# A change to a kernel

A Trainium2 kernel in raw Bass. Each change is traced through the code before it is run; then its result is given, and at the end why.

## The inputs

From the reference program:

~~~python
kernel_name = 'mk_metaformer_d1_conv_nhwc512_r4_652646'
~~~

The reference program's inputs, by name, type and shape:

~~~text
x: float32 [1, 32, 128, 128]
L0_conv_z2: float32 [1, 32, 128, 128]
L0_conv_z3: float32 [1, 32, 128, 128]
L0_conv_ln1_w: float32 [32]
L0_conv_ln1_b: float32 [32]
L0_conv_ln2_w: float32 [32]
L0_conv_ln2_b: float32 [32]
L0_conv_ln3_w: float32 [32]
L0_conv_ln3_b: float32 [32]
L0_conv_ln5_w: float32 [32]
L0_conv_ln5_b: float32 [32]
L0_conv_l1_w: float32 [32, 32]
L0_conv_l1_b: float32 [32]
L0_conv_l2_w: float32 [32, 32]
L0_conv_l2_b: float32 [32]
L0_conv_l3_w: float32 [32, 32]
L0_conv_l3_b: float32 [32]
L0_conv_l4_w: float32 [32, 32]
L0_conv_l4_b: float32 [32]
L0_conv_l5_w: float32 [32, 32]
L0_conv_l5_b: float32 [32]
L0_conv_g1_w: float32 [32, 32]
L0_conv_g1_b: float32 [32]
L0_conv_g2_w: float32 [32, 32]
L0_conv_g2_b: float32 [32]
L0_conv_g3_w: float32 [32, 32]
L0_conv_g3_b: float32 [32]
L0_conv_g4_w: float32 [32, 32]
L0_conv_g4_b: float32 [32]
L0_conv_g5_w: float32 [32, 32]
L0_conv_g5_b: float32 [32]
L0_ffn_W_g: float32 [128, 8]
L0_ffn_w1: float32 [8, 128, 512]
L0_ffn_b1: float32 [8, 512]
L0_ffn_w2: float32 [8, 512, 128]
L0_ffn_b2: float32 [8, 128]
~~~

## The kernel

This version passes the check below. Parts that the changes do not touch are left out, as marked.

~~~python
from contextlib import ExitStack
import concourse.bass as bass
from concourse import mybir
ALU = mybir.AluOpType
ACT = mybir.ActivationFunctionType
F32 = mybir.dt.float32
BF16 = mybir.dt.bfloat16
I32 = mybir.dt.int32
AX = mybir.AxisListType
P = 128
C = 32
Q = P // C
CH = P // Q
NCH = 4
SLOTS = 10
NA = 9
GROUPS = [(0, 5), (5, 7), (7, 9), (9, 10)]
E_ = 8
F = 512
K_ = F // P
TOP = 2
HALF = C + E_ - 2
TILES = 2 * HALF
RING = 8
SIDE = 8
ROW = P + SIDE
WIDE = P + ROW
RS_, BIAS_, P_LO, P_HI, TO_B, TO_OUT = range(6)
NOWHERE = 8000
EPS_C, EPS = 1e-6, 1e-5
def build(nc, x, z2, z3, conv_w, conv_b, ln_p, W_g, w1, b1, w2, b2, out):
    with ExitStack() as ctx:
        def sb(name, shape, dt=F32):
            return ctx.enter_context(nc.sbuf_tensor(name, shape, dt))
        def sem(name):
            return ctx.enter_context(nc.semaphore(name))
        bank = [ctx.enter_context(nc.psum_tensor(f"bank{i}", [P, 512], F32)) for i in range(8)]
        XR = sb("XR", [P, C, ROW])
        X = XR[:, :, SIDE:ROW]
        XRi = XR[:].rearrange("p c w -> p (c w)").bitcast(I32).rearrange("p (c w) -> p c w", c=C)
        Z23 = sb("Z23", [P, 2, C, P])
        Z2, Z3 = Z23[:, 0], Z23[:, 1]
        ZA = sb("ZA", [P, C, P])
        ZB = sb("ZB", [P, C, P])
        ZD = sb("ZD", [P, P, C])
        p2T = sb("p2T", [P, C, P])
        p3T = sb("p3T", [P, C, P])
        z12, z13 = Z2, Z3
        R = sb("R", [P, SLOTS, Q, C])
        RS = sb("RS", [P, SLOTS, Q, C])
        lnp = sb("lnp", [P, 4, 2])
        lnb = sb("lnb", [P, 96])
        braw = sb("braw", [96, C])
        BD = sb("BD", [P, NA, Q, C])
        ldif = sb("ldif", [P, 3])
        blkd = sb("blkd", [P, 3, P])
        ZDf = ZD[:].rearrange("p a b -> p (a b)")
        bsum = ZDf[0:96, 0:P]
        bhi = ZDf[0:96, 2048:2048 + P // 2].bitcast(BF16)
        bmid = ZDf[0:96, 3072:3072 + P // 2].bitcast(BF16)
        BB = sb("BB", [96, P], BF16)
        pick3 = sb("pick3", [96, P], BF16)
        ident = sb("ident", [P, P])
        blk = sb("blk", [P, P])
        cen = sb("cen", [P, P])
        sq = sb("sq", [P, 2, 512])
        sd = sb("sd", [P, 2, 512])
        rn = sb("rn", [P, 2, 512])
        sg = sb("sg", [P, 2, 256])
        epsc = sb("epsc", [P, 1])
        onec = sb("onec", [P, 1])
        bn = sb("bn", [P, C, 6])
        st = sb("st", [P, 8, C])
        mu = sb("mu", [P, P])
        var = sb("var", [P, P])
        rsd = sb("rsd", [P, P])
        sig5 = ZA[:].rearrange("p a b -> p (a b)").rearrange("p (j c) -> p j c", c=C)
        Zt = ZB[:].rearrange("p a b -> p (a b)").rearrange("p (j c) -> p j c", c=C)
        T5 = p2T
        elu_b = p3T[:].rearrange("p a b -> p (a b)")[:, 0:2048].rearrange("p (k n f) -> p k n f", k=2, n=2)
        um, ue = elu_b[:, 0], elu_b[:, 1]
        Z1_ACT = 24
        PIECES = 2
        NZ = 16
        cen_bank = [0, 1, 4, 5, 6, 7]
        proj_bank = [6, 7, 4, 5]
        BIASES = [(5, 7, 6, 0), (7, 9, 6, 256), (9, 10, 7, 0), (4, 5, 7, 128), (0, 4, 5, 0)]
        NORM = [1, 2, 3, 0, 0]
        w1s = Z2.rearrange("p c j -> p (c j)")
        w2s = Z3.rearrange("p c j -> p (c j)")
        b1r = sb("b1r", [E_ * K_, P])
        b1T = sb("b1T", [P, E_ * K_])
        b2s = sb("b2s", [P, E_ * P])
        XT = p2T
        BH = p3T[:].rearrange("p a b -> p (a b)").bitcast(BF16)[:, 0:P * C].rearrange("p (r n) -> p r n", n=C)
        AW = sb("AW", [P, 2, HALF, C], BF16)
        count_r = ZDf.bitcast(BF16)[:, 0:P * C].rearrange("p (r n) -> p r n", n=C)
        wg = sb("wg", [P, E_])
        wg_cen = sb("wg_cen", [P, 32])
        lgT = sb("lgT", [P, 2, 4 * P])
        mean_p = sb("mean_p", [P, P])
        ZAf = ZA[:].rearrange("p a b -> p (a b)")
        rt = ZAf.rearrange("p (k n) -> p k n", k=8)
        te = ZB[:].rearrange("p a b -> p (a b)")[:, 0:TILES * E_].rearrange("p (t e) -> p t e", e=E_)
        rs_ = sb("rs_", [P, 14, C])
        pp = sb("pp", [P, 6, C])
# ... lines 107 to 134 left out
        xrows = nc.dram_tensor("xrows", (C * P + 1, ROW), F32)
        brows = nc.dram_tensor("brows", (HALF * P, WIDE), F32)
        g_in = [sem(f"g_in{i}") for i in range(RING)]
        b_in = [sem(f"b_in{i}") for i in range(RING)]
        sct = [sem(f"sct{i}") for i in range(RING)]
        s = {n: sem(n) for n in (
            "w_in xr_out tbn tst trs wg_in wg_sum wg_set xl_bias txl txlc wgz lgt lgc lgx rt_ dd ds rex es ep2 pg p_set side_set blank_set blank_out wk rank vmm aw_set ve idx_set te_set cst b1_in b1_turned b1_set count_set "
            "ftx fxn fxc fw1 fm1 fad fge fm2 fyb fy").split()}
        s |= {n: sem(n) for n in (
            "ones_set r_zero diag_in lnp_in braw_in bd_in x_in z2a_in z2b_in z3_in "
            "consts lnb_set bd_set bias_mm bsum_set b_step bb_set rs_set mh_set "
            "cenz sqz varz lnz rnz zn z_one z_plus "
            "pr2 sg2 gate2 pr3 sg3 gate3 "
            "xbn xst xrs z1 z1a z1_bias amu acen asq avar ars anorm "
            "t1 t1c t1d pra sga gata g5mm g5s tz tzc tzd ein einc "
            "t5 t5c t5d cen5 sq5 var5 ln5 rn5 norm5 pr5 u5 um5 ue5 y5 x2 out_done").split()}
        block = ctx.enter_context(nc.Block())
        x_v = x.rearrange("a c i j -> i (a c) j")
        out_rows = out.rearrange("a c i j -> (a c i) j")
        def rsqrt(act, out, v, ready, count, done, before):
            act.wait_ge(s[ready], count)
            act.activation(out, v, ACT.Ln).then_inc(s[done], 1)
            act.wait_ge(s[done], before + 1)
            act.activation(out, out, ACT.Exp, scale=-0.5).then_inc(s[done], 1)
        def z1(eng, a, b, signal):
            eng.wait_ge(s["xrs"], 2)
            for c in range(a, b):
                eng.tensor_scalar(ZA[:, c, :], X[:, c, :], st[:, 2, c:c + 1], st[:, 6, c:c + 1],
                                  ALU.subtract, ALU.mult).then_inc(s[signal], 1)
        T5_DVE = (1, 4)
        def t5_copied(eng, n):
            by_dve = sum(t <= n for t in T5_DVE)
            if n in T5_DVE:
                eng.wait_ge(s["t5d"], by_dve)
            else:
                eng.wait_ge(s["t5c"], n + 1 - by_dve)
        def elu_exp(act, n):
            act.wait_ge(s["um5"], n + 1)
            if n >= 2:
                act.wait_ge(s["y5"], n - 1)
            act.activation(ue[:, n % 2, :], um[:, n % 2, :], ACT.Exp).then_inc(s["ue5"], 1)
        def elu_add(dve, n):
            U = sig5[:, 16 * n:16 * n + 16, :].rearrange("p j c -> p (j c)")
            dve.wait_ge(s["ue5"], n + 1)
            dve.scalar_tensor_tensor(U, ue[:, n % 2, :], -1.0, U, ALU.add, ALU.max).then_inc(s["y5"], 1)
        def x_add(pool, n):
            pool.wait_ge(s["y5"], n + 1)
            xs = X[:, :, 16 * n:16 * n + 16].rearrange("p c j -> p j c")
            pool.tensor_tensor(xs, xs, sig5[:, 16 * n:16 * n + 16, :], ALU.add).then_inc(s["x2"], 1)
        def row_stats(dve, eps, tag, base):
            me, mo, ve, vo = bn[:, :, 1], bn[:, :, 4], bn[:, :, 2], bn[:, :, 5]
            dve.tensor_tensor(st[:, 0, :], me, mo, ALU.add).then_inc(s[tag], 1)
            dve.tensor_tensor(st[:, 1, :], me, mo, ALU.subtract).then_inc(s[tag], 1)
            dve.tensor_tensor(st[:, 3, :], ve, vo, ALU.add).then_inc(s[tag], 1)
            dve.wait_ge(s[tag], base + 3)
            dve.tensor_scalar(st[:, 2, :], st[:, 0, :], 0.5, None, ALU.mult)
            dve.scalar_tensor_tensor(st[:, 4, :], st[:, 1, :], 0.25, st[:, 1, :], ALU.mult, ALU.mult)\
                .then_inc(s[tag], 1)
            dve.tensor_scalar(st[:, 7, :], st[:, 3, :], 1.0 / P, eps, ALU.mult, ALU.add).then_inc(s[tag], 1)
            dve.wait_ge(s[tag], base + 5)
            dve.tensor_tensor(st[:, 5, :], st[:, 7, :], st[:, 4, :], ALU.add).then_inc(s[tag], 1)
        def past(eng, signal, n):
            if n > 0:
                eng.wait_ge(signal, n)
        def load_experts(eng, expert_of, quad):
            _, vals = nc.values_load_multi_w_load_instructions(
                tile_e[0:1, 4 * quad:4 * quad + 4], engines=(eng.engine,), min_val=0, max_val=E_ - 1,
                skip_runtime_bounds_check_because="the table's entries are a count of 0 to 8, cut at 7")
            expert_of[quad] = vals
        def tiles(eng, expert_of, *stages):
            for first in (0, HALF):
                for t in range(first - 3, first + HALF):
                    for quad in range(TILES // 4):
                        if quad not in expert_of and 4 * quad <= t + 3 < 4 * quad + 4:
                            load_experts(eng, expert_of, quad)
                    for stage, ahead in stages:
                        if first <= t + ahead < first + HALF:
                            stage(t + ahead)
        def reused(t):
            return 16 * (t // RING)
        def busy_work(pe, n):
            for _ in range(n):
                pe.matmul(bank[3][:, :], blk[:], RS[:, 0:4].rearrange("p s q c -> p (s q c)"), start=True, stop=True)
        def logits(pe, h):
            pe.wait_ge(s["txlc"], 4 * h + 4)
            for g in range(4):
                c = 16 * h + 4 * g
                mm = pe.matmul(bank[6 + h][32 * g:32 * g + 32, :], wg_cen[:],
                               XT[:, c:c + 4, :].rearrange("p c i -> p (c i)"), start=True, stop=True)
            mm.then_inc(s["lgt"], 1)
        def logits_turned(pe, h):
            pe.wait_ge(s["lgc"], h + 1)
            for v in range(4):
                mm = pe.transpose(bank[1 + h][:, v * P:(v + 1) * P], lgT[:, h, v * P:(v + 1) * P], ident[:])
            mm.then_inc(s["lgx"], 1)
        @block.sync
        def _(sp):
            for h in range(0, C, C // 2):
                for q in range(Q):
                    sp.dma_start(Z2[q * C:(q + 1) * C, h:h + C // 2, :], z2[0, :, q * C + h:q * C + h + C // 2, :])\
                        .then_inc(s["z2b_in" if h else "z2a_in"], 16)
            sp.wait_ge(s["r_zero"], 2)
            for q in range(Q):
# ... lines 238 to 247 left out
            sp.dma_start(b1r[:], b1.rearrange("e (k f) -> (e k) f", k=K_)).then_inc(s["b1_in"], 16)
            sp.dma_start(wg[:], W_g).then_inc(s["wg_in"], 16)
            sp.dma_start(b2s[:], b2.rearrange("e h -> (e h)").partition_broadcast(P)).then_inc(s["w_in"], 16)
            sp.wait_ge(s["blank_set"], 3)
            sp.dma_start(brows.ap().rearrange("(t p) w -> p t w", p=P),
                         blank[:].unsqueeze(1).to_broadcast([P, HALF, WIDE])).then_inc(s["blank_out"], 16)
            sp.dma_start(xrows.ap()[C * P:C * P + 1, :], blank[0:1, P:WIDE]).then_inc(s["blank_out"], 16)
            sp.wait_ge(s["ein"], 8)
            sp.dma_start(w1s.rearrange("p (e f) -> p e f", e=E_), w1.rearrange("e h f -> h e f")).then_inc(s["w_in"], 16)
            sp.dma_start(w2s.rearrange("p (e k h) -> p e k h", e=E_, h=P), w2.rearrange("e (k p) h -> p e k h", p=P))\
# ... lines 258 to 273 left out
        def _(pool):
# ... lines 275 to 297 left out
            pool.wait_ge(s["b_step"], 1)
            pool.tensor_tensor(bsum, bsum, bhi[:], ALU.subtract).then_inc(s["b_step"], 1)
            pool.wait_ge(s["b_step"], 2)
            pool.tensor_copy(bmid[:], bsum).then_inc(s["b_step"], 1)
            pool.wait_ge(s["b_step"], 3)
            pool.tensor_tensor(bsum, bsum, bmid[:], ALU.subtract).then_inc(s["b_step"], 1)
            pool.wait_ge(s["z_one"], 1)
            for g in range(NZ):
# ... lines 306 to 308 left out
            for k in range(NCH):
                d = slice(k * CH, (k + 1) * CH)
                pool.wait_ge(s["amu"], 2 * k + 2)
                pool.tensor_tensor(ZA[:, :, d], ZA[:, :, d], mu[:, d].unsqueeze(1).to_broadcast([P, C, CH]),
                                   ALU.subtract).then_inc(s["acen"], 1)
            pool.wait_ge(s["acen"], NCH)
            pool.wait_ge(s["ars"], 2)
# ... lines 316 to 320 left out
            for n in range(7):
                x_add(pool, n)
            pool.wait_ge(s["ein"], 8)
            pool.iota(count_r, pattern=[[1, P], [0, C]], base=0, channel_multiplier=0, **imp)\
                .then_inc(s["count_set"], 1)
# ... lines 326 to 341 left out
            def gather(t):
                if t >= RING:
                    pool.wait_ge(sct[t % RING], reused(t))
                pool.indirect_dma_start(out=ring[:, t % RING, P:WIDE], out_offset=None, in_=xrows.ap(),
                                        in_offset=bass.IndirectOffsetOnAxis(ap=idx[:, t:t + 1], axis=0))\
                    .then_inc(g_in[t % RING], 16)
            def scatter(t):
                pool.wait_ge(s["fy"], t + 1)
                if t < HALF:
                    pool.indirect_dma_start(
                        out=brows.ap(), in_=ring[:, t % RING, :], in_offset=None,
                        out_offset=bass.IndirectOffsetOnAxis(ap=ringi[:, t % RING, P + TO_B:P + TO_B + 1], axis=0),
                        bounds_check=HALF * P - 1, oob_is_err=False).then_inc(sct[t % RING], 16)
                else:
                    pool.indirect_dma_start(
                        out=out_rows, in_=ring[:, t % RING, ROW:WIDE], in_offset=None,
                        out_offset=bass.IndirectOffsetOnAxis(ap=ringi[:, t % RING, P + TO_OUT:P + TO_OUT + 1], axis=0),
                        bounds_check=C * P - 1, oob_is_err=False).then_inc(sct[t % RING], 16)
# ... lines 360 to 369 left out
        def _(pe):
            def centre(g):
                pe.wait_ge(s["z2a_in" if g < 4 else "z2b_in" if g < 8 else "z3_in"], 64)
                if g == 3:
                    pe.wait_ge(s["bsum_set"], 1)
                    pe.wait_ge(s["rs_set"], 5)
                if g >= 6:
                    pe.wait_ge(s["zn"], g - 5)
                pe.matmul(bank[cen_bank[g % 6]][:, :], cen[:], Z23[:, g // 8, 4 * (g % 8):4 * (g % 8) + 4, :]
                          .rearrange("p i j -> p (i j)"), start=True, stop=True).then_inc(s["cenz"], 1)
            pe.wait_ge(s["consts"], 1)
            centre(0)
# ... lines 382 to 385 left out
            for n, (a, b, bk, col) in enumerate(BIASES):
                rows, lhsT = (96, lnb[:]) if n == 2 else (P, blkd[:, NORM[n], :])
                pe.matmul(bank[bk][0:rows, col:col + (b - a) * P], lhsT,
                          R[:, a:b].rearrange("p s q c -> p (s q c)"), start=True, stop=True).then_inc(s["bias_mm"], 1)
            for g in range(NZ):
                if 0 < g < NZ - 2:
# ... lines 392 to 397 left out
            def proj(z, tag, a, m, before):
                if before + m >= 4:
                    pe.wait_ge(s["gate2"], min(16, before + m - 3))
                    if before + m - 3 > 16:
                        pe.wait_ge(s["gate3"], before + m - 3 - 16)
                if before + m < 4:
                    pe.wait_ge(s["zn"], (11, 12, 15, 16)[m])
                pe.wait_ge(s["z_plus"], before // 2 + m // 2 + 1)
                pe.wait_ge(s["rs_set"], 6)
                o = bank[proj_bank[m % 4]]
                for h in range(2):
                    mm = pe.matmul(o[:, 256 * h:256 * h + 256], z[:, 2 * m + h, :],
                                   RS[:, a:a + 2].rearrange("p s q c -> p (s q c)"), start=True, stop=True)
                mm.then_inc(s["pr" + tag], 1)
            for m in range(16):
                proj(Z2, "2", 5, m, 0)
            for m in range(16):
                proj(Z3, "3", 7, m, 16)
            def t1(k):
                pe.wait_ge(s["anorm"], k + 1)
                for h in range(2):
                    n = 2 * k + h
                    if n >= 2:
                        pe.wait_ge(s["t1c" if n % 2 == 0 else "t1d"], n // 2)
                    for v in range(4):
                        j0 = (4 * n + v) * 4
                        mm = pe.transpose(bank[n % 2][:, v * P:(v + 1) * P],
                                          ZD[:, j0:j0 + 4, :].rearrange("p j c -> p (j c)"), ident[:])
                    mm.then_inc(s["t1"], 1)
            for k in range(NCH):
                t1(k)
            pe.wait_ge(s["b1_in"], 16)
            pe.wait_ge(s["t1c"], 4)
            pe.transpose(bank[0][:, 0:E_ * K_], b1r[:], ident[0:E_ * K_, 0:E_ * K_]).then_inc(s["b1_turned"], 1)
            pe.wait_ge(s["wg_in"], 16)
            pe.wait_ge(s["t1d"], 4)
            pe.matmul(bank[1][:, 0:E_], mean_p[:], wg[:], start=True, stop=True).then_inc(s["wg_sum"], 1)
            for n in range(C):
                pe.wait_ge(s["t1c" if n // 4 % 2 == 0 else "t1d"], n // 8 + 1)
                if n >= 4:
                    pe.wait_ge(s["gata"], n - 3)
                else:
                    pe.wait_ge(s["gate3"], 13 + n)
                pe.wait_ge(s["rs_set"], 6)
                pe.matmul(bank[proj_bank[n % 4]][:, :], ZB[:, n, :], RS[:, 0:4].rearrange("p s q c -> p (s q c)"),
                          start=True, stop=True).then_inc(s["pra"], 1)
                g = n // 4
                if n % 4 == 0:
                    if g >= 2:
                        pe.wait_ge(s["g5s"], g - 1)
                mm = pe.matmul(bank[2 + g % 2][:, (n % 4) * P:(n % 4 + 1) * P], ZB[:, n, :],
                               RS[:, 4].rearrange("p q c -> p (q c)"), start=True, stop=True)
                if n % 4 == 3:
                    mm.then_inc(s["g5mm"], 1)
            pe.wait_ge(s["gata"], C)
            for n in range(-2, 8):
                if n < 6:
                    t = n + 2
                    if t >= 2:
                        pe.wait_ge(s["tzc" if t % 2 == 0 else "tzd"], t // 2)
                    else:
                        pe.wait_ge(s["b1_set"], 1)
                        pe.wait_ge(s["wg_set"], 1)
                    for v in range(4):
                        mm = pe.transpose(bank[t % 2][:, v * P:(v + 1) * P], z13[:, 4 * t + v, :], ident[:])
                    mm.then_inc(s["tz"], 1)
                if n >= 0:
                    pe.wait_ge(s["tzc" if n % 2 == 0 else "tzd"], n // 2 + 1)
                    if n >= 4:
                        pe.wait_ge(s["einc"], n - 3)
                    for v in range(4):
                        c = 4 * n + v
                        o = bank[4 + n % 4][:, v * P:(v + 1) * P]
                        pe.matmul(o, p2T[:, c, :], z12[:, c, :], start=True, stop=False)
                        mm = pe.matmul(o, ZDf[:, c * P:(c + 1) * P], p3T[:, c, :], start=False, stop=True)
                    mm.then_inc(s["ein"], 1)
            def t5(n):
                if n:
                    t5_copied(pe, n - 1)
                else:
                    pe.wait_ge(s["einc"], 8)
                for v in range(4):
                    mm = pe.transpose(bank[0][:, v * P:(v + 1) * P],
                                      Zt[:, 16 * n + 4 * v:16 * n + 4 * v + 4, :].rearrange("p j c -> p (j c)"),
                                      ident[:])
                mm.then_inc(s["t5"], 1)
            def centre5(n):
                t5_copied(pe, n)
                if n >= 3:
                    pe.wait_ge(s["norm5"], n - 2)
                pe.matmul(bank[1 + n % 3][:, :], cen[:], T5[:, 4 * n:4 * n + 4, :].rearrange("p a b -> p (a b)"),
                          start=True, stop=True).then_inc(s["cen5"], 1)
            def var5(n):
                pe.wait_ge(s["sq5"], n + 1)
                if n >= 2:
                    pe.wait_ge(s["ln5"], n - 1)
                pe.matmul(bank[4 + n % 2][:, :], blk[:], sq[:, n % 2, :], start=True, stop=True).then_inc(s["var5"], 1)
            def proj5(n):
                pe.wait_ge(s["norm5"], n + 1)
                if n >= 2:
                    pe.wait_ge(s["u5"], n - 1)
                o = bank[6 + n % 2]
                pe.wait_ge(s["bb_set"], 3)
                pe.matmul(o[:, :], pick3[:], BB[:, :].unsqueeze(1).to_broadcast([96, 4, P]),
                          start=True, stop=False)
                for v in range(4):
                    mm = pe.matmul(o[:, v * P:(v + 1) * P], T5[:, 4 * n + v, :], RS[:, 9].rearrange("p q c -> p (q c)"),
                                   start=False, stop=(v == 3))
                mm.then_inc(s["pr5"], 1)
            for n in range(-2, 9):
                for stage, ahead in ((t5, 2), (centre5, 1), (var5, 0), (proj5, -1)):
# ... lines 509 to 511 left out
            for n in range(8):
# ... lines 513 to 515 left out
                for v in range(4):
                    mm = pe.transpose(bank[4 + n % 2][:, v * P:(v + 1) * P], X[:, 4 * n + v, :], ident[:])
                mm.then_inc(s["txl"], 1)
                if n == 5:
                    logits(pe, 0)
# ... lines 521 to 528 left out
            for n in range(C):
# ... lines 530 to 533 left out
                mm = pe.matmul(bank[0][:, 0:2 * HALF], BH[:, :, n], AW[:, :, :, n].rearrange("p a t -> p (a t)"),
                               start=(n == 0), stop=(n == C - 1))
            mm.then_inc(s["ve"], 1)
            pe.wait_ge(s["te_set"], 4)
            expert_of = {}
            def x_turn(t):
                if t < HALF:
                    pe.wait_ge(s["fxn"], t + 1)
                else:
                    pe.wait_ge(b_in[t % RING], 16 * ((t - HALF) // RING + 1))
                past(pe, s["fxc"], t - 1)
                pe.transpose(bank[t % 2][:, 0:P], ring[:, t % RING, 0:P], ident[:]).then_inc(s["ftx"], 1)
            def up(n):
                pe.wait_ge(s["fxc"], n + 1)
                past(pe, s["fad"], n - 1)
                pe.wait_ge(s["fw1"], n + 1)
                for k in range(K_):
                    mm = pe.matmul(bank[2 + n % 2][:, k * P:(k + 1) * P], w1t[:, n % 2, k * P:(k + 1) * P],
                                   xgT[:, n % 2, :], start=True, stop=True)
                mm.then_inc(s["fm1"], 1)
            def down(n):
                e = expert_of[n // 4][n % 4]
                pe.wait_ge(s["fge"], n + 1)
                past(pe, s["fyb"], n - 1)
                for k in range(K_):
                    mm = pe.matmul(bank[6 + n % 2][:, 0:P], hg[:, n % 2, k * P:(k + 1) * P],
                                   w2s[:, bass.ds(e * F + k * P, P)], start=(k == 0), stop=(k == K_ - 1))
                mm.then_inc(s["fm2"], 1)
            tiles(pe, expert_of, (x_turn, 2), (up, 1), (down, 0))
        @block.scalar
        def _(act):
            act.preload_act_table_set("natural_log_exp_and_others")
            act.wait_ge(s["mh_set"], 7)
            def square(g):
                act.wait_ge(s["cenz"], g + 1)
                if g >= 2:
                    act.wait_ge(s["varz"], g - 1)
                act.activation(sq[:, g % 2, :], bank[cen_bank[g % 6]][:, :], ACT.Square).then_inc(s["sqz"], 1)
# ... lines 572 to 578 left out
                act.activation(sd[:, g % 2, :], bank[2 + g % 2][:, :], ACT.Ln, bias=epsc[:, 0:1])\
                    .then_inc(s["lnz"], 1)
                act.wait_ge(s["lnz"], g + 1)
                act.activation(rn[:, g % 2, :], sd[:, g % 2, :], ACT.Exp, scale=-0.5).then_inc(s["rnz"], 1)
                if g == 10:
                    rsqrt(act, st[:, 6, :], st[:, 5, :], "xst", 6, "xrs", 0)
            def sigma(tag, m, before):
                act.wait_ge(s["pr" + tag], m + 1)
                if m >= 2:
                    act.wait_ge(s["gate" + tag], m - 1)
                elif before:
                    act.wait_ge(s["gate2"], 15 + m)
                act.activation(sg[:, m % 2, :].rearrange("p (h n) -> p h n", h=2),
                               bank[proj_bank[m % 4]][:].rearrange("p (h t n) -> p h t n", h=2, t=2)[:, :, 1, :],
                               ACT.Sigmoid).then_inc(s["sg" + tag], 1)
            def t1_copy(n):
                act.wait_ge(s["t1"], n + 1)
                act.activation(ZB[:, 4 * n:4 * n + 4, :].rearrange("p a b -> p (a b)"), bank[n % 2][:, :], ACT.Copy,
                               bias=1.0)\
                    .then_inc(s["t1c"], 1)
            for m in range(16):
                sigma("2", m, 0)
                if m < (C - Z1_ACT) // 2:
                    act.wait_ge(s["z1_bias"], 1)
                    for c in range(Z1_ACT + 2 * m, Z1_ACT + 2 * m + 2):
                        act.activation(ZA[:, c, :], X[:, c, :], ACT.Identity, scale=st[:, 6, c:c + 1],
                                       bias=st[:, 4, c:c + 1]).then_inc(s["z1a"], 1)
                if m in (6, 8, 10, 12):
                    k = m // 2 - 3
                    act.wait_ge(s["acen"], k + 1)
                    act.activation(ZB[:].rearrange("p a b -> p (a b)")[:, k * CH * C:(k + 1) * CH * C],
                                   ZA[:, :, k * CH:(k + 1) * CH].rearrange("p c j -> p j c"), ACT.Square)\
                        .then_inc(s["asq"], 1)
            for m in range(16):
                sigma("3", m, 16)
                if m == 0:
                    act.preload_act_table_set("natural_log_exp_and_others")
                    rsqrt(act, rsd[:], var[:], "avar", 8, "ars", 0)
            for n in range(0, 8, 2):
                t1_copy(n)
            act.wait_ge(s["b1_turned"], 1)
            act.activation(b1T[:], bank[0][:, 0:E_ * K_], ACT.Copy).then_inc(s["b1_set"], 1)
            for n in range(C):
                act.wait_ge(s["pra"], n + 1)
                if n >= 2:
                    act.wait_ge(s["gata"], n - 1)
                else:
                    act.wait_ge(s["gate3"], 15 + n)
                act.activation(sg[:, n % 2, :].rearrange("p (h n) -> p h n", h=2),
                               bank[proj_bank[n % 4]][:].rearrange("p (h t n) -> p h t n", h=2, t=2)[:, :, 1, :],
                               ACT.Sigmoid).then_inc(s["sga"], 1)
                if n % 4 == 3:
                    g = n // 4
                    act.wait_ge(s["g5mm"], g + 1)
                    act.activation(sig5[:, 16 * g:16 * g + 16, :].rearrange("p j c -> p (j c)"),
                                   bank[2 + g % 2][:, :], ACT.Sigmoid).then_inc(s["g5s"], 1)
            def tz_copy(n):
                act.wait_ge(s["tz"], n + 1)
                act.activation(ZDf[:, 512 * n:512 * n + 512], bank[n % 2][:, :], ACT.Copy).then_inc(s["tzc"], 1)
            def z_copy(n):
                act.wait_ge(s["ein"], n + 1)
                act.activation(Zt[:, :, 4 * n:4 * n + 4].rearrange("p j c -> p c j"),
                               bank[4 + n % 4][:, :].rearrange("p (c j) -> p c j", c=4), ACT.Copy).then_inc(s["einc"], 1)
            for n in range(-2, 8):
                if n < 6 and n % 2 == 0:
                    tz_copy(n + 2)
                if n >= 0:
                    z_copy(n)
            def t5_copy(n):
                if n in T5_DVE:
                    return
                act.wait_ge(s["t5"], n + 1)
                act.activation(T5[:, 4 * n:4 * n + 4, :].rearrange("p a b -> p (a b)"), bank[0][:, :],
                               ACT.Copy).then_inc(s["t5c"], 1)
            def square5(n):
                act.wait_ge(s["cen5"], n + 1)
                if n >= 2:
                    act.wait_ge(s["var5"], n - 1)
                act.activation(sq[:, n % 2, :], bank[1 + n % 3][:, :], ACT.Square).then_inc(s["sq5"], 1)
            def rsqrt5(n):
                act.wait_ge(s["var5"], n + 1)
                if n >= 2:
                    act.wait_ge(s["norm5"], n - 1)
                act.activation(sd[:, n % 2, :], bank[4 + n % 2][:, :], ACT.Ln, bias=epsc[:, 0:1]).then_inc(s["ln5"], 1)
                act.wait_ge(s["ln5"], n + 1)
                act.activation(rn[:, n % 2, :], sd[:, n % 2, :], ACT.Exp, scale=-0.5).then_inc(s["rn5"], 1)
# ... lines 665 to 671 left out
            def logits_copy(h):
                act.wait_ge(s["lgt"], h + 1)
                act.activation(lgT[:, h, :], bank[6 + h][:, :], ACT.Copy).then_inc(s["lgc"], 1)
# ... lines 675 to 695 left out
            def gelu(n):
                act.wait_ge(s["fad"], n + 1)
                past(act, s["fm2"], n - 1)
                act.activation(hg[:, n % 2, :], hs[:, n % 2, :], ACT.Gelu).then_inc(s["fge"], 1)
            def w1_copy(n):
                e = expert_of[n // 4][n % 4]
                past(act, s["fm1"], n - 1)
                act.activation(w1t[:, n % 2, :], w1s[:, bass.ds(e * F, F)], ACT.Copy).then_inc(s["fw1"], 1)
            def x_normed(t):
                if t < HALF:
                    x = ring[:, t % RING, :]
                    act.wait_ge(g_in[t % RING], 16 * (t // RING + 1))
                    act.activation(x[:, 0:P], x[:, ROW:WIDE], ACT.Identity, scale=x[:, P + RS_:P + RS_ + 1],
                                   bias=x[:, P + BIAS_:P + BIAS_ + 1]).then_inc(s["fxn"], 1)
            tiles(act, expert_of, (w1_copy, 2), (x_normed, 3), (gelu, 1))
        @block.vector
        def _(dve):
            dve.memset(R[:], 0.0).then_inc(s["r_zero"], 1)
            dve.memset(wg_cen[:], 0.0).then_inc(s["wgz"], 1)
            dve.memset(BD[:], 0.0).then_inc(s["r_zero"], 1)
            dve.memset(pick3[:], 0.0).then_inc(s["mh_set"], 1)
# ... lines 717 to 729 left out
            dve.wait_ge(s["mh_set"], 10 + Q)
            dve.tensor_tensor(cen[:], ident[:], blk[:], ALU.subtract).then_inc(s["consts"], 1)
            dve.wait_ge(s["lnp_in"], 64)
            dve.tensor_copy(lnb[:], lnp[:, 3, 1:2].to_broadcast([P, 96])).then_inc(s["lnb_set"], 1)
            dve.tensor_tensor(ldif[:], lnp[:, 0:3, 1], lnp[:, 0:3, 0], ALU.subtract).then_inc(s["bd_set"], 1)
            dve.wait_ge(s["bd_set"], 1)
            for g in range(3):
                dve.tensor_scalar(blkd[:, g, :], blk[:], ldif[:, g:g + 1], None, ALU.mult).then_inc(s["lnb_set"], 1)
            dve.wait_ge(s["diag_in"], 64)
            dve.tensor_scalar(RS[:, NA], R[:, NA], lnp[:, 3, 0:1], None, ALU.mult).then_inc(s["rs_set"], 1)
            dve.wait_ge(s["braw_in"], 16)
            for n, (a, b, bk, col) in enumerate(BIASES):
                dve.wait_ge(s["bias_mm"], (2, 2, 4, 4, 5)[n])
                prod = bank[bk][0:96 if n == 2 else P, col:col + (b - a) * P]
                if n == 2:
                    dve.tensor_tensor(bsum.rearrange("p (q c) -> p q c", c=C), prod.rearrange("p (q c) -> p q c", c=C),
                                      braw[:].unsqueeze(1).to_broadcast([96, Q, C]), ALU.add).then_inc(s["bsum_set"], 1)
                else:
                    dve.scalar_tensor_tensor(RS[:, a:b], R[:, a:b], lnp[:, NORM[n], 0:1],
                                             prod.rearrange("p (s q c) -> p s q c", q=Q, c=C), ALU.mult, ALU.add)\
                        .then_inc(s["rs_set"], 1)
            for g in range(NZ):
                dve.wait_ge(s["rnz"], g + 1)
                dve.tensor_tensor(Z23[:, g // 8, 4 * (g % 8):4 * (g % 8) + 4, :].rearrange("p i j -> p (i j)"),
                                  bank[cen_bank[g % 6]][:, :], rn[:, g % 2, :], ALU.mult).then_inc(s["zn"], 1)
                if 2 <= g < 10:
# ... lines 756 to 768 left out
                if g == 10:
                    dve.wait_ge(s["bd_in"], 64)
                    dve.wait_ge(s["rs_set"], 5)
                    dve.scalar_tensor_tensor(RS[:, 0:NA], BD[:], 1.0 / C, RS[:, 0:NA], ALU.mult, ALU.add)\
                        .then_inc(s["rs_set"], 1)
                if g == 11:
                    dve.wait_ge(s["mh_set"], 7)
                    dve.wait_ge(s["b_step"], 4)
                    dve.tensor_copy(BB[0:1, :], bhi[0:1, :]).then_inc(s["bb_set"], 1)
                    dve.tensor_copy(BB[32:33, :], bmid[32:33, :]).then_inc(s["bb_set"], 1)
                    dve.tensor_copy(BB[64:65, :], bsum[64:65, :]).then_inc(s["bb_set"], 1)
            def gate(dst, tag, m):
                dve.wait_ge(s["sg" + tag], m + 1)
                dve.tensor_tensor(
                    dst[:].rearrange("p c (q i) -> p i q c", q=Q)[:, 2 * m:2 * m + 2],
                    bank[proj_bank[m % 4]][:, :].rearrange("p (h t q c) -> p h t q c", h=2, t=2, q=Q)[:, :, 0],
                    sg[:, m % 2, :].rearrange("p (h q c) -> p h q c", h=2, q=Q), ALU.mult)\
                    .then_inc(s["gate" + tag], 1)
            for m in range(16):
                gate(p2T, "2", m)
                if m < 2:
                    z1(dve, 16 + m * (Z1_ACT - 16) // 2, 16 + (m + 1) * (Z1_ACT - 16) // 2, "z1")
                if m in (2, 4, 6, 8):
                    k = m // 2 - 1
                    d = slice(k * CH, (k + 1) * CH)
                    dve.wait_ge(s["z1"], Z1_ACT)
                    dve.wait_ge(s["z1a"], C - Z1_ACT)
                    dve.tensor_reduce(mu[:, d], ZA[:, :, d].rearrange("p c j -> p j c"), AX.X, ALU.add)\
                        .then_inc(s["amu"], 1)
                    dve.wait_ge(s["amu"], 2 * k + 1)
                    dve.tensor_scalar(mu[:, d], mu[:, d], 1.0 / C, None, ALU.mult).then_inc(s["amu"], 1)
                if m in (9, 11, 13, 15):
                    k = (m - 9) // 2
                    d = slice(k * CH, (k + 1) * CH)
                    dve.wait_ge(s["asq"], k + 1)
                    dve.tensor_reduce(var[:, d], ZB[:].rearrange("p a b -> p (a b)")[:, k * CH * C:(k + 1) * CH * C]
                                      .rearrange("p (j c) -> p j c", c=C), AX.X, ALU.add).then_inc(s["avar"], 1)
                    dve.wait_ge(s["avar"], 2 * k + 1)
                    dve.tensor_scalar(var[:, d], var[:, d], 1.0 / C, EPS, ALU.mult, ALU.add).then_inc(s["avar"], 1)
            for m in range(16):
                gate(p3T, "3", m)
            for n in range(1, 8, 2):
                dve.wait_ge(s["t1"], n + 1)
                dve.tensor_scalar(ZB[:, 4 * n:4 * n + 4, :].rearrange("p a b -> p (a b)"), bank[1][:, :], 1.0, None, ALU.add)\
                    .then_inc(s["t1d"], 1)
            for n in range(C):
                if n == 2:
                    dve.wait_ge(s["wg_sum"], 1)
                    dve.wait_ge(s["wgz"], 1)
                    dve.tensor_tensor(wg_cen[:, 0:E_], wg[:], bank[1][:, 0:E_], ALU.subtract).then_inc(s["wg_set"], 1)
                dve.wait_ge(s["sga"], n + 1)
                dve.tensor_tensor(
                    Z23[:, :, :, 4 * n:4 * n + 4].rearrange("p h c j -> p h j c"),
                    bank[proj_bank[n % 4]][:, :].rearrange("p (h t j c) -> p h t j c", h=2, t=2, c=C)[:, :, 0],
                    sg[:, n % 2, :].rearrange("p (h j c) -> p h j c", h=2, c=C), ALU.mult).then_inc(s["gata"], 1)
            for n in range(1, 8, 2):
                dve.wait_ge(s["tz"], n + 1)
                dve.tensor_copy(ZDf[:, 512 * n:512 * n + 512], bank[1][:, :]).then_inc(s["tzd"], 1)
            def norm5(n):
                dve.wait_ge(s["rn5"], n + 1)
                dve.tensor_tensor(T5[:, 4 * n:4 * n + 4, :].rearrange("p a b -> p (a b)"), bank[1 + n % 3][:, :],
                                  rn[:, n % 2, :], ALU.mult).then_inc(s["norm5"], 1)
            def elu_u(n):
                dve.wait_ge(s["pr5"], n + 1)
                if n >= 2:
                    dve.wait_ge(s["ue5"], n - 1)
                dve.wait_ge(s["g5s"], 8)
                U = sig5[:, 16 * n:16 * n + 16, :].rearrange("p j c -> p (j c)")
                dve.tensor_tensor(U, bank[6 + n % 2][:, :], U, ALU.mult).then_inc(s["u5"], 1)
                dve.wait_ge(s["u5"], n + 1)
                dve.tensor_scalar(um[:, n % 2, :], U, 0.0, None, ALU.min).then_inc(s["um5"], 1)
            for n in range(-1, 10):
                if n + 2 in T5_DVE:
                    dve.wait_ge(s["t5"], n + 3)
                    dve.tensor_copy(T5[:, 4 * (n + 2):4 * (n + 3), :].rearrange("p a b -> p (a b)"), bank[0][:, :])\
                        .then_inc(s["t5d"], 1)
                if 0 <= n < 8:
                    norm5(n)
                if 0 <= n - 1 < 8:
# ... lines 848 to 860 left out
            def step(ins):
                ins.then_inc(s["rt_"], 1)
                done[0] += 1
                dve.wait_ge(s["rt_"], done[0])
            def ce(k):
                return rt[:, k, 0:C * E_].rearrange("p (c e) -> p c e", e=E_)
            def over_e(v):
                return v.unsqueeze(2).to_broadcast([P, C, E_])
            def over_c(v):
                return v.unsqueeze(1).to_broadcast([P, C, E_])
            def kec(k):
                return rt[:, k, :].rearrange("p (k e c) -> p k e c", k=TOP, e=E_)
            dve.wait_ge(s["cst"], 8)
            dve.wait_ge(s["lgx"], 2)
            D, m1 = ce(0), rs_[:, 0, :]
            for h in range(2):
                L = bank[1 + h][:, :].rearrange("p (v g e) -> p g v e", v=4, g=4)[:, :, :, 0:E_]
                m1h = m1[:, 16 * h:16 * h + 16].rearrange("p (g v) -> p g v", g=4)
                step(dve.tensor_reduce(m1h, L, AX.X, ALU.max))
                dve.tensor_tensor(D[:, 16 * h:16 * h + 16, :].rearrange("p (g v) e -> p g v e", g=4), L,
                                  m1h.unsqueeze(3).to_broadcast([P, 4, 4, E_]), ALU.subtract).then_inc(s["dd"], 1)
            dve.wait_ge(s["dd"], 2)
            r1, m2, r2, R2 = rs_[:, 1, :], rs_[:, 2, :], rs_[:, 3, :], rs_[:, 4:6, :]
# ... lines 884 to 904 left out
            dve.tensor_tensor(cnt[:].rearrange("p (k e) -> p k e", k=TOP), re_[:, 0], hot[:, :, :, 0], ALU.add)\
                .then_inc(s["wk"], 1)
            dve.tensor_tensor(rt[:, 7, :], rt[:, 4, :], rt[:, 3, :], ALU.subtract).then_inc(s["rt_"], 1)
            done[0] += 1
            p1, p2, first_lo, first_hi = rs_[:, 8, :], rs_[:, 9, :], rs_[:, 10, :], rs_[:, 11, :]
# ... lines 910 to 948 left out
            def same(out, what, count, n):
                return dve.tensor_tensor(out, what.unsqueeze(1).to_broadcast([P, count, n]),
                                         count_r[:, 0:count, 0:n], ALU.is_equal)
# ... lines 952 to 979 left out
            def x_copy(n):
                dve.wait_ge(s["ftx"], n + 1)
                past(dve, s["fm1"], n - 1)
                dve.tensor_copy(xgT[:, n % 2, :], bank[n % 2][:, 0:P]).then_inc(s["fxc"], 1)
            def add_b1(n):
                e = expert_of[n // 4][n % 4]
                dve.wait_ge(s["fm1"], n + 1)
                past(dve, s["fge"], n - 1)
                dve.tensor_tensor(hs[:, n % 2, :].rearrange("p (k t) -> p k t", k=K_),
                                  bank[2 + n % 2][:, :].rearrange("p (k t) -> p k t", k=K_),
                                  b1T[:, bass.ds(e * K_, K_)].unsqueeze(2).to_broadcast([P, K_, P]), ALU.add)\
                    .then_inc(s["fad"], 1)
            def add_b2(n):
                e = expert_of[n // 4][n % 4]
                dve.wait_ge(s["fm2"], n + 1)
                past(dve, s["fy"], n - 1)
                dve.tensor_tensor(yb[:, n % 2, :], bank[6 + n % 2][:, 0:P], b2s[:, bass.ds(e * P, P)], ALU.add)\
                    .then_inc(s["fyb"], 1)
                x = ring[:, n % RING, :]
                p = P + (P_LO if n < HALF else P_HI)
                dve.wait_ge(s["fyb"], n + 1)
                dve.scalar_tensor_tensor(x[:, ROW:WIDE], yb[:, n % 2, :], x[:, p:p + 1], x[:, ROW:WIDE],
                                         ALU.mult, ALU.add).then_inc(s["fy"], 1)
            tiles(dve, expert_of, (x_copy, 2), (add_b1, 1), (add_b2, 0))
def kernel(**inputs):
    import numpy as np
    import concourse.bacc as _bacc
    from concourse.bass_utils import run_bass_kernel_spmd as _run
    c = {k[8:]: np.asarray(v) for k, v in inputs.items() if k.startswith("L0_conv_")}
    names = ["l1", "g1", "l2", "g2", "g5", "l3", "g3", "l4", "g4", "l5"]
    arrays = {
        "x": np.asarray(inputs["x"]), "z2": c["z2"], "z3": c["z3"],
        "conv_w": np.stack([c[n + "_w"] for n in names], axis=1),
        "conv_b": np.stack([c[n + "_b"] for n in names]),
        "ln_p": np.stack([np.stack([c[f"ln{i}_w"], c[f"ln{i}_b"]], axis=1) for i in (1, 2, 3, 5)], axis=1),
    }
    for n in ("W_g", "w1", "b1", "w2", "b2"):
        arrays[n] = np.asarray(inputs["L0_ffn_" + n])
    nc = _bacc.Bacc("TRN2", target_bir_lowering=False, num_devices=1)
    feeds, args = {}, []
    for name, a in arrays.items():
        a = np.ascontiguousarray(a)
        feeds[f"in_{name}"] = a
        args.append(nc.dram_tensor(f"in_{name}", a.shape, mybir.dt.from_np(a.dtype), kind="ExternalInput").ap())
    args.append(nc.dram_tensor("out", (1, C, P, P), F32, kind="ExternalOutput").ap())
    build(nc, *args)
    r = _run(nc, [feeds], core_ids=[0])
    return r.results[0]["out"]
~~~

## The check

Each version is built for the chip and then run in the instruction-level simulator with its race detector on. The run must end, and the outputs must be finite and agree with the reference within bounds. A version can fail by a data race, a semaphore race, a deadlock, NaN or inf, wrong values, a read of memory that it has not written, or a refusal by the build. The simulator fills memory that was never written with NaN and refuses most reads of bytes that still belong to an earlier tile.

## Change 1, to the kernel above

~~~diff
--- before.py
+++ after.py
@@ -34,7 +34,8 @@
             return ctx.enter_context(nc.sbuf_tensor(name, shape, dt))
         def sem(name):
             return ctx.enter_context(nc.semaphore(name))
-        bank = [ctx.enter_context(nc.psum_tensor(f"bank{i}", [P, 512], F32)) for i in range(8)]
+        banks = ctx.enter_context(nc.psum_tensor("bank", [P, 8 * 512], F32))
+        bank = [banks[:, 512 * i:512 * i + 512] for i in range(8)]
         XR = sb("XR", [P, C, ROW])
         X = XR[:, :, SIDE:ROW]
         XRi = XR[:].rearrange("p c w -> p (c w)").bitcast(I32).rearrange("p (c w) -> p c w", c=C)
@@ -66,7 +67,7 @@
         sq = sb("sq", [P, 2, 512])
         sd = sb("sd", [P, 2, 512])
         rn = sb("rn", [P, 2, 512])
-        sg = sb("sg", [P, 2, 256])
+        sg = sb("sg", [P, 2, 512])
         epsc = sb("epsc", [P, 1])
         onec = sb("onec", [P, 1])
         bn = sb("bn", [P, C, 6])
@@ -146,7 +147,7 @@
             "cenz sqz varz lnz rnz zn z_one z_plus "
             "pr2 sg2 gate2 pr3 sg3 gate3 "
             "xbn xst xrs z1 z1a z1_bias amu acen asq avar ars anorm "
-            "t1 t1c t1d pra sga gata g5mm g5s tz tzc tzd ein einc "
+            "t1 t1c t1d pra sga gata g5s tz tzc tzd ein einc "
             "t5 t5c t5d cen5 sq5 var5 ln5 rn5 norm5 pr5 u5 um5 ue5 y5 x2 out_done").split()}
         block = ctx.enter_context(nc.Block())
         x_v = x.rearrange("a c i j -> i (a c) j")
@@ -215,6 +216,12 @@
         def busy_work(pe, n):
             for _ in range(n):
                 pe.matmul(bank[3][:, :], blk[:], RS[:, 0:4].rearrange("p s q c -> p (s q c)"), start=True, stop=True)
+        def four(m):
+            at = 2048 * (1 - m % 2)
+            return banks[:, at:at + 2048].rearrange("p (q w) -> p q w", q=Q)[:, :, 0:320]\
+                .rearrange("p q (k s c) -> p q k s c", k=2, s=5)
+        def sga(n):
+            return sg[:].rearrange("p m (k q h c) -> p (m k) q h c", k=2, q=Q, h=2)[:, n % 4]
         def logits(pe, h):
             pe.wait_ge(s["txlc"], 4 * h + 4)
             for g in range(4):
@@ -432,24 +439,27 @@
             pe.wait_ge(s["wg_in"], 16)
             pe.wait_ge(s["t1d"], 4)
             pe.matmul(bank[1][:, 0:E_], mean_p[:], wg[:], start=True, stop=True).then_inc(s["wg_sum"], 1)
-            for n in range(C):
-                pe.wait_ge(s["t1c" if n // 4 % 2 == 0 else "t1d"], n // 8 + 1)
-                if n >= 4:
-                    pe.wait_ge(s["gata"], n - 3)
+            for m in range(C // 2):
+                pe.wait_ge(s["t1c" if m // 2 % 2 == 0 else "t1d"], m // 4 + 1)
+                if m >= 2:
+                    pe.wait_ge(s["gata"], 2 * m - 2)
+                    pe.wait_ge(s["g5s"], m - 1)
+                elif m == 1:
+                    pe.wait_ge(s["t1c"], 4)
+                    pe.wait_ge(s["t1d"], 4)
+                    pe.wait_ge(s["b1_set"], 1)
+                    pe.wait_ge(s["wg_set"], 1)
                 else:
-                    pe.wait_ge(s["gate3"], 13 + n)
+                    pe.wait_ge(s["gate3"], 16)
                 pe.wait_ge(s["rs_set"], 6)
-                pe.matmul(bank[proj_bank[n % 4]][:, :], ZB[:, n, :], RS[:, 0:4].rearrange("p s q c -> p (s q c)"),
-                          start=True, stop=True).then_inc(s["pra"], 1)
-                g = n // 4
-                if n % 4 == 0:
-                    if g >= 2:
-                        pe.wait_ge(s["g5s"], g - 1)
-                mm = pe.matmul(bank[2 + g % 2][:, (n % 4) * P:(n % 4 + 1) * P], ZB[:, n, :],
-                               RS[:, 4].rearrange("p q c -> p (q c)"), start=True, stop=True)
-                if n % 4 == 3:
-                    mm.then_inc(s["g5mm"], 1)
+                for k in range(2):
+                    for q in range(Q):
+                        d = slice(q * C, (q + 1) * C)
+                        mm = pe.matmul(bank[4 * (1 - m % 2) + q][:, 160 * k:160 * k + 160], ZB[d, 2 * m + k, :],
+                                       RS[d, 0:5, q, :], start=True, stop=True)
+                mm.then_inc(s["pra"], 1)
             pe.wait_ge(s["gata"], C)
+            pe.wait_ge(s["g5s"], C // 2)
             for n in range(-2, 8):
                 if n < 6:
                     t = n + 2
@@ -588,7 +598,7 @@
                     act.wait_ge(s["gate" + tag], m - 1)
                 elif before:
                     act.wait_ge(s["gate2"], 15 + m)
-                act.activation(sg[:, m % 2, :].rearrange("p (h n) -> p h n", h=2),
+                act.activation(sg[:, m % 2, 0:256].rearrange("p (h n) -> p h n", h=2),
                                bank[proj_bank[m % 4]][:].rearrange("p (h t n) -> p h t n", h=2, t=2)[:, :, 1, :],
                                ACT.Sigmoid).then_inc(s["sg" + tag], 1)
             def t1_copy(n):
@@ -618,20 +628,17 @@
                 t1_copy(n)
             act.wait_ge(s["b1_turned"], 1)
             act.activation(b1T[:], bank[0][:, 0:E_ * K_], ACT.Copy).then_inc(s["b1_set"], 1)
-            for n in range(C):
-                act.wait_ge(s["pra"], n + 1)
-                if n >= 2:
-                    act.wait_ge(s["gata"], n - 1)
-                else:
-                    act.wait_ge(s["gate3"], 15 + n)
-                act.activation(sg[:, n % 2, :].rearrange("p (h n) -> p h n", h=2),
-                               bank[proj_bank[n % 4]][:].rearrange("p (h t n) -> p h t n", h=2, t=2)[:, :, 1, :],
-                               ACT.Sigmoid).then_inc(s["sga"], 1)
-                if n % 4 == 3:
-                    g = n // 4
-                    act.wait_ge(s["g5mm"], g + 1)
-                    act.activation(sig5[:, 16 * g:16 * g + 16, :].rearrange("p j c -> p (j c)"),
-                                   bank[2 + g % 2][:, :], ACT.Sigmoid).then_inc(s["g5s"], 1)
+            for m in range(C // 2):
+                act.wait_ge(s["pra"], m + 1)
+                for k in range(2):
+                    n = 2 * m + k
+                    if n >= 4:
+                        act.wait_ge(s["gata"], n - 3)
+                    else:
+                        act.wait_ge(s["gate3"], 16)
+                    act.activation(sga(n), four(m)[:, :, k, 1:4:2, :], ACT.Sigmoid).then_inc(s["sga"], 1)
+                act.activation(sig5[:, 8 * m:8 * m + 8, :].rearrange("p (k q) c -> p q k c", k=2),
+                               four(m)[:, :, :, 4, :], ACT.Sigmoid).then_inc(s["g5s"], 1)
             def tz_copy(n):
                 act.wait_ge(s["tz"], n + 1)
                 act.activation(ZDf[:, 512 * n:512 * n + 512], bank[n % 2][:, :], ACT.Copy).then_inc(s["tzc"], 1)
@@ -782,7 +789,7 @@
                 dve.tensor_tensor(
                     dst[:].rearrange("p c (q i) -> p i q c", q=Q)[:, 2 * m:2 * m + 2],
                     bank[proj_bank[m % 4]][:, :].rearrange("p (h t q c) -> p h t q c", h=2, t=2, q=Q)[:, :, 0],
-                    sg[:, m % 2, :].rearrange("p (h q c) -> p h q c", h=2, q=Q), ALU.mult)\
+                    sg[:, m % 2, 0:256].rearrange("p (h q c) -> p h q c", h=2, q=Q), ALU.mult)\
                     .then_inc(s["gate" + tag], 1)
             for m in range(16):
                 gate(p2T, "2", m)
@@ -811,16 +818,13 @@
                 dve.wait_ge(s["t1"], n + 1)
                 dve.tensor_scalar(ZB[:, 4 * n:4 * n + 4, :].rearrange("p a b -> p (a b)"), bank[1][:, :], 1.0, None, ALU.add)\
                     .then_inc(s["t1d"], 1)
+            dve.wait_ge(s["wg_sum"], 1)
+            dve.wait_ge(s["wgz"], 1)
+            dve.tensor_tensor(wg_cen[:, 0:E_], wg[:], bank[1][:, 0:E_], ALU.subtract).then_inc(s["wg_set"], 1)
             for n in range(C):
-                if n == 2:
-                    dve.wait_ge(s["wg_sum"], 1)
-                    dve.wait_ge(s["wgz"], 1)
-                    dve.tensor_tensor(wg_cen[:, 0:E_], wg[:], bank[1][:, 0:E_], ALU.subtract).then_inc(s["wg_set"], 1)
                 dve.wait_ge(s["sga"], n + 1)
-                dve.tensor_tensor(
-                    Z23[:, :, :, 4 * n:4 * n + 4].rearrange("p h c j -> p h j c"),
-                    bank[proj_bank[n % 4]][:, :].rearrange("p (h t j c) -> p h t j c", h=2, t=2, c=C)[:, :, 0],
-                    sg[:, n % 2, :].rearrange("p (h j c) -> p h j c", h=2, c=C), ALU.mult).then_inc(s["gata"], 1)
+                dve.tensor_tensor(Z23[:, :, :, 4 * n:4 * n + 4].rearrange("p h c j -> p j h c"),
+                                  four(n // 2)[:, :, n % 2, 0:4:2, :], sga(n), ALU.mult).then_inc(s["gata"], 1)
             for n in range(1, 8, 2):
                 dve.wait_ge(s["tz"], n + 1)
                 dve.tensor_copy(ZDf[:, 512 * n:512 * n + 512], bank[1][:, :]).then_inc(s["tzd"], 1)
@@ -832,7 +836,7 @@
                 dve.wait_ge(s["pr5"], n + 1)
                 if n >= 2:
                     dve.wait_ge(s["ue5"], n - 1)
-                dve.wait_ge(s["g5s"], 8)
+                dve.wait_ge(s["g5s"], C // 2)
                 U = sig5[:, 16 * n:16 * n + 16, :].rearrange("p j c -> p (j c)")
                 dve.tensor_tensor(U, bank[6 + n % 2][:, :], U, ALU.mult).then_inc(s["u5"], 1)
                 dve.wait_ge(s["u5"], n + 1)
~~~

### Trace

1. The diff in order.
   - `bank` becomes eight 512-column views of one PSUM tensor `banks` [P, 4096].
   - `sg` grows from [P,2,256] to [P,2,512].
   - Semaphore `g5mm` goes.
   - `four(m)` views four banks and `sga(n)` gives four quarter slots of `sg`.
   - The PE loop over 32 `n` becomes 16 `m` of eight K=32 matmuls, with new waits; a `g5s` wait is added before the tz loop.
   - `sigma` and `gate` use `sg[:, m % 2, 0:256]`.
   - The ACT loop does two `sga` sigmoids and one `g5s` sigmoid per `m`.
   - On DVE the `wg_cen` subtract moves before the loop, the `gata` multiply reads `four`, and `elu_u` waits for `g5s` at 16.

2. Allocation. `banks` is 4096 × 4 = 16 KiB per partition, all eight banks, the same total as before. View i starts at byte 2048·i, so each view is one bank. `sg` grows by 2 KiB per partition; lines 107 to 134 are left out, so the total cannot be formed, and the growth is small.

3. Are the views shaped alike? `four(0)` has `at` = 2048, banks 4 to 7; `four(1)` has banks 0 to 3. Each bank's first 320 columns split as k=2, s=5, c=32. `four(m)[:, :, k, 1:4:2, :]` takes slots 1 and 3: [P,4,2,32]. `sga(n)` merges m (stride 512) and k (stride 256) into four slots and gives [P,4,2,32]. The multiply takes slots 0 and 2 in the same shape, and its output "p j h c" is [P,4,2,32]. The old layout was (h t), so t=1 was slots 1 and 3: equal. For `sig5`, row 8m + 4k + q is 4n + q, as in the old 16g + 4(n%4) + q. Shapes and indices agree.

4. Do the K=32 matmuls give the same sums? `ZB[d, 2*m+k, :]` is [32,128] and `RS[d, 0:5, q, :]` is [32,5,32], 160 columns. The old product used block-diagonal weights: `blk`-shaped bias products, and an `R` set to zero with blocks loaded by DMA lines partly left out. Only block q then contributes to output column block q, which is what is kept. The outputs of k=0 and k=1 in one bank are columns 0:160 and 160:320. Both use `start=True`, which clears bits and not data, and nothing accumulates there. The values close.

5. Can row tiles collide? Row tile q writes only bank 4·(1−m%2)+q, so different row tiles have different banks, which is what the Trainium skill's PSUM page asks. Partition starts 0/32/64/96 are legal row positions. The single increment on the last matmul covers all eight, since the TensorE page states that matmuls complete in program order.

6. PE waits before reuse.
   - m=0: `t1c`≥1, `gate3`≥16; banks 4 to 7 were last read by the 16 `gate3` multiplies. Closed.
   - m=1: `t1c`≥4, `t1d`≥4, `b1_set`, `wg_set`; these release banks 0 and 1. Banks 2 and 3 held the variance products, consumed before `zn`, which earlier projections need.
   - m=2: `gata`≥2, `g5s`≥1, exactly the readers of m=0. m=15: `gata`≥28, `g5s`≥14, the readers of m=13.
   - Data: m=2 and 3 use `t1d`≥1, m=15 `t1d`≥4; group m//2 matches.
   - After the loop, `gata`≥32 and `g5s`≥16 free all banks for tz and ein.

7. Deadlock? DVE waits for `wg_sum` before its loop; PE issues it before its own loop, after `t1d`≥4, which DVE has already issued. `b1_set` needs `b1_turned`, also before the PE loop. ACT at n=5 needs `gata`≥2, and DVE reaches that from `sga` 2. No cycle.

8. `sg` reuse: slot n%4 at n=4 waits for `gata`≥1, the reader of n=0; n=31 waits for 28. For n below 4, `gate3`≥16 covers the older use. `sig5` aliases `ZA`: `pra`≥1 means PE has passed `anorm` 4, which follows the normalisation in left-out lines. Closed as far as printed.

9. Are two engines in one PSUM bank at once? For m=0, ACT issues the sigmoid for n=0 on banks 4 to 7 and increments `sga` to 1. It then issues the sigmoid for n=1 with only `gate3`≥16 as a wait, again on banks 4 to 7, then the `sig5` sigmoid on the same banks. DVE waits for `sga`≥1 and runs the n=0 multiply, which also reads banks 4 to 7. Nothing orders DVE's n=0 read against ACT's n=1 read: ACT waits for `gata` n−3, which at n=5 is 2, the previous pair only. The DVE multiply for n=1 likewise meets the `sig5` sigmoid. All partitions are used, so the quadrants coincide. The Trainium skill's PSUM page says that ScalarE and VectorE reading the same bank and quadrant together raise a collision, reads against reads and disjoint columns included.

10. Did the old code have this? There ACT was on `proj_bank[(n+1)%4]` while DVE was on `proj_bank[n%4]`, and the `g5s` read used banks 2 and 3. The bias loop waits (2,2,4,4,5) until both products of one bank are done before DVE reads either. The old loops kept engines bank by bank; the new loop puts a pair n, n+1 and the fifth slot into the same four banks, and the overlap repeats on every m.

11. Weighing. Values, indices, reuse waits and progress all close. The remaining fault is the ACT/DVE overlap inside one group of four banks, met from m=0 on practically any schedule. Both accesses are reads, so a detector that counts only pairs with a write would let it through; by the PSUM rule it is a bank conflict. The forecast is a bank-conflict race, with considerable doubt on that point.

Verdict before the run: it fails with a data race (chance of passing: 45 in 100).

### Result

The version failed with a data race.

~~~text
PsumBankConflict: PSUM bank conflict (core 0): DVE READ(bank) and the earlier Activation READ(bank) both use PSUM bank 4, partitions 0-31, and nothing orders them: the earlier instruction is Activation instruction #104 and engine DVE is only synchronized with Activation instructions through #102.
Prior Instruction I-5249 : ACT Activation out=[dt.float32@ZA_set:[[4096, 128], [32, 4], [128, 2], [1, 32]]] in=[dt.float32@bank_set+2176:[[4096, 128], [512, 4], [160, 2], [1, 32]], 0, 1, 0] func=ActivationFunctionType.Sigmoid  update:S[g5s]++1
Current Instruction I-6843 : DVE TensorTensor wait:S[sga]>=1 out=[dt.float32@Z23_set:[[8192, 128], [1, 4], [128, 64]]] in=[dt.float32@bank_set+2048:[[4096, 128], [512, 4], [64, 2], [1, 32]], dt.float32@sg_set:[[1024, 128], [1, 256]]] op=AluOpType.mult  update:S[gata]++1
~~~

## Trying a fix

Step 9 found this: Activation #104 is the `g5s` sigmoid of m=0, while `sga`>=1 synchronizes DVE only through #102. The repair must hold each multiply until `g5s` counts its whole group; ACT's next group then uses the other four banks.

~~~diff
--- before.py
+++ after.py
@@ -824,4 +824,5 @@
             for n in range(C):
                 dve.wait_ge(s["sga"], n + 1)
+                dve.wait_ge(s["g5s"], n // 2 + 1)
                 dve.tensor_tensor(Z23[:, :, :, 4 * n:4 * n + 4].rearrange("p h c j -> p j h c"),
                                   four(n // 2)[:, :, n % 2, 0:4:2, :], sga(n), ALU.mult).then_inc(s["gata"], 1)
~~~

`g5s` at n // 2 + 1 follows all three ACT reads of that group, and ACT returns to those banks only after PE has waited for `gata`. No cycle arises: ACT's group m needs at most `gata` 2m-2, which needs only `g5s` m-1. The remaining risk is a second fault hidden behind the first, in the row-tiled matmuls or left-out lines; the printed waits give no sign of one. Chance of passing: 88 in 100.

The patched version passed the check.

The check confirms the one-line patch: no conflict is reported, the run ends and the values agree; it was not run on a chip. It cures the fault. Both multiplies of a group now follow all three of its ACT reads, so the overlap within a group is given up, and work on the two groups of four banks may still overlap. The kept `sga` wait is now implied by the `g5s` wait. The "must" in the try is too strong: ACT could instead have waited for `gata` before each further read of the group, which would order the same reads the other way.

## Why change 1 failed

By the Trainium skill's PSUM page, two engines' accesses to one bank and quadrant need an order, reads included; on a chip an overlap raises an error, on 20 of 20 executes for ScalarE-read with VectorE-read, and colliding readers mostly get wrong data. Before the change, `proj_bank` gave four successive n a bank each, and PE reused one only after `gata`; DVE's multiplies never read the fifth gate's banks.

The trace in hindsight. The forecast was right, and step 9 decided it. It tied the `sig5` sigmoid explicitly only to the multiply for n=1, where the check reports it against the one for n=0; the missing order is the same.

One detail in step 9 is false: at n=5 `gata`≥2 is "the previous pair only". n=5 belongs to m=2, and 2 covers n=0 and 1, which is m=0, two pairs back and the last user of the same banks.

Step 11's doubt whether a detector counts read against read is settled: it does. Step 4 rested on left-out DMA lines for which blocks of `R` are loaded over its printed `memset` to zero, step 8 on left-out normalisation lines. The patched version keeps the lines those steps judged, and its pass agrees with both conclusions without showing the left-out lines.

To carry over. When a change packs several results into shared PSUM banks, list every access by each engine to a bank and quadrant, and check that any two accesses by different engines are ordered one way or the other, reads against reads included.
